# A change to a kernel

A Trainium2 kernel in raw Bass. Each change is traced through the code before it is run; then its result is given, and at the end why.

## The inputs

The reference program's inputs, by name, type and shape:

~~~text
x: float32 [4, 256, 256]
ctx_2048: float32 [4, 512, 256]
mask_Bx1xSxS2_ff0: float32 [4, 1, 256, 512]
mask_BxS2_bf1: bool [4, 512]
mask_BxS2_ik0: int32 [4, 512]
L0_xattn_ln1_scale: float32 [256]
L0_xattn_ln1_offset: float32 [256]
L0_xattn_wq1: float32 [256, 2048]
L0_xattn_bq1: float32 [2048]
L0_xattn_wk1: float32 [256, 2048]
L0_xattn_bk1: float32 [2048]
L0_xattn_wv1: float32 [256, 2048]
L0_xattn_bv1: float32 [2048]
L0_xattn_wo1: float32 [2048, 256]
L0_xattn_bo1: float32 [256]
L0_xattn_bias_k1: float32 [1, 1, 16, 128]
L0_xattn_bias_v1: float32 [1, 1, 16, 128]
L0_xattn_ln2_scale: float32 [256]
L0_xattn_ln2_offset: float32 [256]
L0_xattn_wq2: float32 [256, 2048]
L0_xattn_bq2: float32 [2048]
L0_xattn_wk2: float32 [256, 2048]
L0_xattn_bk2: float32 [2048]
L0_xattn_wv2: float32 [256, 2048]
L0_xattn_bv2: float32 [2048]
L0_xattn_wo2: float32 [2048, 256]
L0_xattn_bo2: float32 [256]
L0_xattn_bias_k2: float32 [1, 1, 16, 128]
L0_xattn_bias_v2: float32 [1, 1, 16, 128]
L0_xattn_ln_mlp_scale: float32 [256]
L0_xattn_ln_mlp_offset: float32 [256]
L0_xattn_w_fc1: float32 [256, 1024]
L0_xattn_b_fc1: float32 [1024]
L0_xattn_w_fc2: float32 [1024, 256]
L0_xattn_b_fc2: float32 [256]
L1_xattn_Wq: float32 [256, 256]
L1_xattn_bq: float32 [256]
L1_xattn_Wk: float32 [256, 64]
L1_xattn_bk: float32 [64]
L1_xattn_Wv: float32 [256, 64]
L1_xattn_bv: float32 [64]
L1_xattn_Wo: float32 [256, 256]
L1_xattn_bo: float32 [256]
L1_xattn_gamma: float32 [256]
L1_xattn_beta: float32 [256]
L2_xattn_Wq: float32 [256, 256]
L2_xattn_Wk: float32 [256, 256]
L2_xattn_Wv: float32 [256, 256]
L2_xattn_Wo: float32 [256, 256]
L2_xattn_ln_gamma: float32 [256]
L2_xattn_ln_beta: float32 [256]
L2_xattn_gate: float32 [1]
L3_xattn_q_w: float32 [256, 256]
L3_xattn_q_b: float32 [256]
L3_xattn_kv_w: float32 [256, 512]
L3_xattn_kv_b: float32 [512]
L3_xattn_out_w: float32 [256, 256]
L3_xattn_out_b: float32 [256]
L3_xattn_postnorm_w: float32 [256]
L3_xattn_mlp_w1: float32 [256, 1024]
L3_xattn_mlp_b1: float32 [1024]
L3_xattn_mlp_w2: float32 [1024, 256]
L3_xattn_mlp_b2: float32 [256]
~~~

## The kernel

This version passes the check below. Parts that the changes do not touch are left out, as marked.

~~~python
import numpy as np
import concourse.bass as bass
from concourse import mybir
from contextlib import ExitStack
FP32 = mybir.dt.float32
FP32R = mybir.dt.float32r
INT32 = mybir.dt.int32
UINT8 = mybir.dt.uint8
ALU = mybir.AluOpType
ACT = mybir.ActivationFunctionType
AX = mybir.AxisListType
P = 128
B, Q, S, D = 4, 256, 512, 256
# ... lines 14 to 16 left out
KD = D // P
QT = Q // P
# ... lines 19 to 45 left out
def semaphores(nc, ctx, prefix=""):
# ... lines 47 to 50 left out
    def make(name):
        taken.append(nc.alloc_semaphore(prefix + name))
# ... lines 53 to 57 left out
        sb = lambda n, s, d=FP32: ctx.enter_context(nc.sbuf_tensor(n, s, d))
        self.ident = sb("ident", [P, P])
        self.xs = sb("xs", [P, XT, D])
# ... lines 61 to 65 left out
def load_stage(nc, sh, x_dram, ctx_dram):
    CT = C // P
    with ExitStack() as ctx:
        sem = semaphores(nc, ctx)
# ... lines 70 to 128 left out
def attention0(nc, sh, packs, ln_cols, u_init, wq_dram, lk_dram, bq_lk_dram, passes=2, pairs=NP0):
    NC, NM = len(CHUNKS0), len(MIXES0)
# ... lines 131 to 141 left out
    with ExitStack() as ctx:
        sb = lambda n, s, d=FP32: ctx.enter_context(nc.sbuf_tensor(n, s, d))
        sem = semaphores(nc, ctx)
# ... lines 145 to 186 left out
        t_bank = lambda g: sh.one(3 + g % 2)
# ... lines 188 to 304 left out
        def _(pe):
# ... lines 306 to 364 left out
            def turn(it, g):
# ... lines 366 to 434 left out
        def _(act):
# ... lines 436 to 456 left out
            def exp(it, g):
# ... lines 458 to 464 left out
                act.activation(learned_e[:, at], lk_pair[:, b * QT + qt, hh:hh + 1], ACT.Exp, bias=neg_max[:, at],
                               scale=-1.0).then_inc(learned_e_ready, 1)
            def pt_high_part(it, g):
                u = g // 2
                act.wait_ge(turned, TILE1.after(it, g))
                if g % 2 == 0:
                    before = n_mix["mix", u - 2] if u >= 2 else n_mix["mix", u + 2 * B - 2] - NM
# ... lines 472 to 493 left out
            with act.Fori(0, passes) as a:
# ... lines 495 to 497 left out
                for k in range(KD):
                    act.wait_ge(h_turned, a * KD + k + 1)
                    act.activation(h_full[:, k, :].rearrange("p (h n) -> p h n", h=2), sh.bank[k][:], ACT.Identity,
                                   scale=lncol[:, 0, k:k + 1], bias=lncol[:, 1, k:k + 1]).then_inc(h_scaled, 1)
# ... lines 502 to 520 left out
        def _(dve):
# ... lines 522 to 553 left out
            def tile_max(it, g):
# ... lines 555 to 561 left out
                dve.tensor_tensor_reduce(out=junk[:, g % 2, :], in0=s_bank(g), in1=zeros[:].broadcast_to([P, S]),
                                         scale=-SC0, scalar=lk_pair[:, b * QT + qt, hh:hh + 1],
# ... lines 564 to 607 left out
            with dve.Fori(0, passes) as a:
# ... lines 609 to 630 left out
                for n, x in enumerate(EARLY0):
# ... lines 632 to 635 left out
                    for k, h in products[n::len(EARLY0)]:
                        part = slice(h * HD0, (h + 1) * HD0)
                        dve.tensor_tensor_reduce(out=wq_all[:, k, part], in0=wq_all[:, k, part], in1=lk_rows[:, part],
                                                 scale=1.0, scalar=0.0, op0=ALU.mult, op1=ALU.add,
                                                 accum_out=wq_lk[:, k, h:h + 1])
                dve.tensor_tensor_reduce(out=bq_lk[:, 0, :], in0=bq_lk[:, 0, :], in1=bq_lk[:, 1, :],
                                         scale=-SC0, scalar=0.0, op0=ALU.mult, op1=ALU.add,
# ... lines 643 to 655 left out
        self.name, self.NH, self.HD, self.KVH, self.SK, self.scale = name, heads, hd, kv_heads, keys, scale
# ... lines 657 to 663 left out
        self.KT = keys // P
# ... lines 665 to 681 left out
        last = 2 * self.UQ - 1
# ... lines 683 to 698 left out
def small_attention(nc, sh, L, k_src, weights, cols_dram, rows_dram, mask_dram, gate_dram, dest):
    HD, UQ, GT, KH, SK, KT, PW = L.HD, L.UQ, L.GT, L.KH, L.SK, L.KT, L.PW
# ... lines 701 to 709 left out
    with ExitStack() as ctx:
        sb = lambda n, s, d=FP32: ctx.enter_context(nc.sbuf_tensor(L.name + n, s, d))
        sem = semaphores(nc, ctx, L.name)
        w_raw = sb("w_raw", [P, KD, L.W])
        w_hi, w_lo = sb("w_hi", [P, KD, L.W], FP32R), sb("w_lo", [P, KD, L.W], FP32R)
        cols = sb("cols", [P, 4])
        rows = sb("rows", [P, L.KF + D])
        gate = sb("gate", [P, 1])
# ... lines 718 to 725 left out
        pt = sb("pt", [P, 2, 4, KT, P])
# ... lines 727 to 735 left out
        av_sb = sb("av_sb", [P, P])
        inv = sb("inv", [P, 4])
        attn, result = (w_raw[:, i, 0:QT * D].rearrange("p (t d) -> p t d", t=QT) for i in range(2))
        attn_hi, attn_lo = sb("attn_hi", [P, KD, Q], FP32R), sb("attn_lo", [P, KD, Q], FP32R)
# ... lines 740 to 864 left out
        def _(pe):
# ... lines 866 to 909 left out
            def turn(it, g):
# ... lines 911 to 974 left out
        def _(act):
# ... lines 976 to 996 left out
            def exp(it, g):
# ... lines 998 to 1000 left out
                act.activation(to, to, ACT.Exp, bias=at,
                               scale=-1.0).then_inc(exp_ready, 1)
# ... lines 1003 to 1044 left out
            if L is L2:
                act.wait_ge(small_loaded, NSM * 16)
                act.activation(gate[:], gate[:], ACT.Tanh).then_inc(gate_ready, 1)
# ... lines 1048 to 1058 left out
        def _(dve):
            def chunk(it, x, start=False):
# ... lines 1061 to 1064 left out
                if kind == "x":
                    dve.tensor_tensor(src[1][:, :, S:S + Q], c_bank.rearrange("p (k q) -> p k q", k=KD),
                                      src[0][:, :, S:S + Q].bitcast(FP32), ALU.subtract).then_inc(chunk_used, 1)
                elif kind == "q":
# ... lines 1069 to 1072 left out
                    dve.tensor_tensor(q_part[1][:], q_full[:], q_part[0][:].bitcast(FP32), ALU.subtract).then_inc(chunk_used, 1)
# ... lines 1074 to 1104 left out
            def mix(it, x):
                kind, j = x
                n = MIX.after(it, L.n_mix[x])
                if kind == "back":
                    dve.wait_ge(mix_done, n)
                    by_head = m_bank[:, 0:P].rearrange("p (h d) -> p h d", h=4)
                    dve.reciprocal(inv[:], by_head[:, :, HD]).then_inc(inv_ready, 1)
                    dve.wait_ge(inv_ready, it * halves + j + 1)
# ... lines 1113 to 1116 left out
                elif kind == "turn":
                    dve.wait_ge(attn_high, it + 1)
                    dve.tensor_tensor(attn_lo[:], m_bank.rearrange("p (k q) -> p k q", k=KD), attn_hi[:].bitcast(FP32),
                                      ALU.subtract).then_inc(mix_used, 1)
                elif kind == "out":
# ... lines 1122 to 1128 left out
                    dve.tensor_tensor(dest[:, at, :], result, sh.xs[:, at, :], ALU.add).then_inc(result_ready, 1)
# ... lines 1130 to 1153 left out
            for k in range(KD):
                for n in range(2):
                    dve.wait_ge(w_high, 2 * k + n + 1)
                    part = slice(n * (L.W // 2), (n + 1) * (L.W // 2))
                    dve.tensor_tensor(w_lo[:, k, part], w_raw[:, k, part], w_hi[:, k, part].bitcast(FP32), ALU.subtract)\
                       .then_inc(w_split, 1)
            dve.wait_ge(small_loaded, NSM * 16)
            if L is not L2:
                dve.memset(gate[:], 1.0).then_inc(gate_ready, 1)
            dve.wait_ge(gate_ready, 1)
            dve.tensor_scalar(cols[:, 0:2], cols[:, 0:2], L.scale, None, ALU.mult).then_inc(cols_ready, 1)
            for x in L.early:
                chunk(-1, x, start=True)
                if x[0] == "x" and key_mask:
                    dve.wait_ge(mask_loaded, 16)
                    dve.tensor_scalar(mask_bias[:], mask_raw[:], 0.0, -MASKED, ALU.is_equal, ALU.mult).then_inc(mask_row_steps, 1)
# ... lines 1170 to 1180 left out
class Masked:
    def __init__(self, name, keys, scale):
        self.name, self.SK, self.scale = name, keys, scale
        self.KT = keys // P
# ... lines 1185 to 1192 left out
        for b in range(B):
            order += [("q", b)] + [("k", b, kk, seg) for kk in range(KD) for seg in segs]
            order += [("v", b, c) for c in range(self.KT // 2)] + ([("x", b + 2)] if b + 2 < B else [])
# ... lines 1196 to 1200 left out
NH, HD, H8 = 16, 16, 8
ROWS_S, ROWS_T = 49, 51
NG = 4 * B
def key_masked_attention(nc, sh, L, k_src, weights, cols_dram, rows_dram, mask_dram, gate_dram, dest):
    SK, KT, U, NS, PW = L.SK, L.KT, L.U, L.NS, L.PW
    src_hi, src_lo = k_src
    gated = gate_dram is not None
    with ExitStack() as ctx:
        sb = lambda n, s, d=FP32: ctx.enter_context(nc.sbuf_tensor(L.name + n, s, d))
        sem = semaphores(nc, ctx, L.name)
        w_raw = sb("w_raw", [P, KD, L.W])
        w_hi, w_lo = sb("w_hi", [P, KD, L.W], FP32R), sb("w_lo", [P, KD, L.W], FP32R)
        cols = sb("cols", [P, 4])
        rows = sb("rows", [P, 2 * D])
        gate = sb("gate", [P, 1])
        x_t = [sb(f"x_t_{n}", [P, KD, T], FP32R) for n in ("hi", "lo")]
        q_full = sb("q_full", [P, KD, Q])
        q_part = [sb(f"q_{n}", [P, KD, Q], FP32R) for n in ("hi", "lo")]
        k_part = [sb(f"k_{n}", [P, KD, SK], FP32R) for n in ("hi", "lo")]
        q_stack = [sb(f"q_stack{i}", [P, 2, Q], FP32R) for i in range(4)]
# ... lines 1221 to 1227 stand in the diff
        mask_words = S // 4 if mask_dram.dtype == UINT8 else S
# ... lines 1229 to 1252 stand in the diff
        av_bank = sh.one(7)[:, 0:Q]
        s_pair = lambda n: sh.bank[n % 2][:]
        ring, ring_index = [], {}
        for G in range(NG + 4):
            for s in range(NS):
                if 0 <= G - 2 < NG:
                    ring.append(("st", G - 2, s))
                if s == 2 and 0 <= G - 1 < NG:
                    ring.append(("shift", G - 1))
                if s == 5 and 0 <= G - 3 < NG:
# ... lines 1263 to 1269 stand in the diff
        t_bank = lambda use: sh.one(4 + ring_index[use] % 3)
        back_bank = lambda G: t_bank(("back", G))[:, 0:2 * P]
        shift_bank = lambda G: t_bank(("shift", G))[0:8, 0:P]
        def bank_free(engine, use):
            n = ring_index[use]
            if n < 3:
                return
            before = ring[n - 3]
# ... lines 1278 to 1290 stand in the diff
        av_slots = {4 * u + 6: u for u in range(U)}
        def key_tile(b, t, n=1):
            if t * P < S:
                return [s[:, :, b * S + t * P:b * S + (t + n) * P] for s in (src_hi, src_lo)]
            at = b * Q + t * P - S
            return [s[:, :, at:at + n * P] for s in x_t]
        @block.sync
        def _(sp):
            def load_stacks(G):
                b, kk, h8 = G // 4, G // 2 % 2, G % 2 * 4
                if G % 4 == 0:
                    sp.wait_ge(q_stored, (b + 1) * 48)
                if G % 2 == 0:
                    sp.wait_ge(k_stored[kk], (b + 1) * 48 * len(L.segs))
                if G >= 4:
                    sp.wait_ge(st_done, (G - 3) * NS)
                for half in range(2):
# ... lines 1308 to 1310 left out
                    sp.dma_start(q_stack[G % 4][half * 64:half * 64 + 3 * HD, :, :].bitcast(FP32),
                                 q_rows[b, kk].rearrange("(r h) q -> r h q", h=H8)[:, at:at + 2, :]).then_inc(stack_loaded[G % 4], 16)
            def load_shift(G):
                sp.wait_ge(shift_ready, G + 1)
                for half in range(2):
                    for n in range(2):
                        row = half * 64 + ROWS_S + n
                        sp.dma_start(q_stack[G % 4][row:row + 1, :, :].bitcast(FP32),
                                     shift[n][half * 4:half * 4 + 4, :].bitcast(FP32)).then_inc(shift_loaded, 16)
            sp.dma_start(w_raw[:], weights.rearrange("(k p) w -> p k w", p=P)).then_inc(weights_loaded, 16)
            sp.dma_start(mask_raw, mask_dram).then_inc(mask_loaded, 16)
            sp.wait_ge(mask_ready, 2)
            for kk in range(KD):
                sp.dma_start(k_rows[:, kk, 3 * HD * H8:, :], mask_bias.broadcast_to([B, H8, SK])).then_inc(mask_stored, 16)
            sp.wait_ge(mask_stored, 32)
            sp.wait_ge(setup_done, 8)
            for b in range(B):
                sp.wait_ge(chunk_used, L.n_chunk["q", b] + 1)
                for r in range(3):
                    sp.dma_start(q_rows[b, :, r * P:(r + 1) * P, :].rearrange("k p q -> p k q"),
                                 q_part[r // 2][:].bitcast(FP32)).then_inc(q_stored, 16)
# ... lines 1332 to 1341 left out
            for G in range(NG):
                load_shift(G)
                if G + 3 < NG:
                    load_stacks(G + 3)
        @block.gpsimd
        def _(pool):
            def blank_values(b):
                pool.memset(values[:, b], 0.0).then_inc(values_blank, 1)
                pool.wait_ge(values_blank, 2 * b + 1)
                pool.memset(values[:, b, :, :, HD:HD + 1], 1.0).then_inc(values_blank, 1)
            pool.memset(mask_bias, 0.0).then_inc(mask_ready, 1)
            blank_values(0)
            for i in range(4):
                pool.memset(q_stack[i][:].bitcast(FP32), 1.0).then_inc(setup_done, 1)
# ... lines 1356 to 1365 stand in the diff
                kind, b = L.chunks[n][0:2]
                bank = sh.one(n % 8)
                if n >= 8:
                    pe.wait_ge(chunk_used, n - 7)
                if kind == "x":
                    for k in range(KD):
                        for t in range(QT):
                            last = pe.transpose(bank[:, k * Q + t * P:k * Q + (t + 1) * P],
                                                sh.xs[:, b * QT + t, k * P:(k + 1) * P], sh.ident[:])
                elif kind == "q":
                    pe.wait_ge(w_split, 4)
                    pe.wait_ge(chunk_used, L.n_chunk["x", b] + 1)
                    for half in range(KD):
                        at = slice(half * P, (half + 1) * P)
# ... lines 1380 to 1382 left out
                elif kind == "k":
                    kk, (_, key, width) = L.chunks[n][2:]
                    at = slice(D + kk * P, D + (kk + 1) * P)
# ... lines 1386 to 1388 left out
                else:
                    at = slice(2 * D, 3 * D)
# ... lines 1391 to 1396 left out
            def scores(G, i):
# ... lines 1398 to 1401 left out
                if L.parts == 1:
                    if n >= 2:
                        pe.wait_ge(max_done, n - 1)
                    for half in range(2):
                        at = slice(half * 64, half * 64 + ROWS_S)
                        pe.matmul(s_pair(n)[:, half, :], q_stack[G % 4][at, pair, qt * P:(qt + 1) * P],
                                  k_stack[G % 4][at, pair, :], start=True, stop=True).then_inc(scores_done, 1)
                else:
                    for half in range(2):
                        at = slice(half * 64, half * 64 + ROWS_S)
                        if n >= 1:
                            pe.wait_ge(max_done, 2 * n + half - 1)
# ... lines 1414 to 1416 left out
                        last.then_inc(scores_done, 1)
            def shift_rows(G):
                pe.wait_ge(max_done, (G + 1) * NSC)
                bank_free(pe, ("shift", G))
                pe.matmul(shift_bank(G), neg_max[:, G % 2, :], sh.ident[:], start=True, stop=True).then_inc(shift_turned, 1)
            def scores_turned(G, s):
                u, h = s // 4, head_order[s % 4]
                base, pair = pair_of(h)
                if s == 0:
                    pe.wait_ge(shift_loaded, (G + 1) * 64)
                bank_free(pe, ("st", G, s))
                rows_of = slice(base, base + ROWS_T)
                for k in range(2):
                    at = slice((2 * u + k) * P, (2 * u + k + 1) * P)
                    last = pe.matmul(t_bank(("st", G, s))[:, k * Q:(k + 1) * Q], k_stack[G % 4][rows_of, pair, at],
                                     q_stack[G % 4][rows_of, pair, :], start=True, stop=True)
                last.then_inc(st_done, 1)
            def av(G, i):
                pe.wait_ge(exp_done, G * NS + (i // 2 + 1) * 4)
                if i == 0 and G > 0:
# ... lines 1437 to 1443 stand in the diff
                bank_free(pe, ("back", G))
                for qt in range(QT):
                    last = pe.transpose(back_bank(G)[:, qt * P:(qt + 1) * P], av_sb[:, qt * P:(qt + 1) * P], sh.ident[:])
                last.then_inc(back_done, 1)
            def turn(b):
                pe.wait_ge(back_used, 4 * b + 4)
                bank_free(pe, ("turn", b))
                for k in range(KD):
                    for t in range(QT):
                        last = pe.transpose(t_bank(("turn", b))[:, k * Q + t * P:k * Q + (t + 1) * P],
                                            attn[:, t, k * P:(k + 1) * P], sh.ident[:])
                last.then_inc(turn_done, 1)
            def outward(b):
                pe.wait_ge(attn_ready, b + 1)
                bank_free(pe, ("out", b))
                at = slice(3 * D, 4 * D)
                for t in range(QT):
                    for k in range(KD):
                        last = mm3(pe, t_bank(("out", b))[:, t * D:(t + 1) * D],
                                   attn_hi[:, k, t * P:(t + 1) * P], attn_lo[:, k, t * P:(t + 1) * P],
                                   w_hi[:, k, at], w_lo[:, k, at], k == 0, k == KD - 1)
                last.then_inc(out_done, 1)
# ... lines 1466 to 1470 left out
            for G in range(NG + 4):
                for s in range(NS):
                    if 0 <= G - 2 < NG:
                        scores_turned(G - 2, s)
                    if G < NG and s in pair_slots:
                        scores(G, pair_slots[s])
                    for late in range(2):
                        if s + late * NS in av_slots and 0 <= G - 2 - late < NG:
                            for k in range(2):
                                av(G - 2 - late, 2 * av_slots[s + late * NS] + k)
                    if s == 2 and 0 <= G - 1 < NG:
                        shift_rows(G - 1)
                    if s == 5 and 0 <= G - 3 < NG:
# ... lines 1484 to 1490 stand in the diff
            def chunk(n):
                kind, b = L.chunks[n][0:2]
                bank = sh.one(n % 8)
                if kind != "v":
                    act.wait_ge(chunk_done, n + 1)
                if kind == "x":
                    act.activation(x_t[0][:, :, b * Q:(b + 1) * Q], bank.rearrange("p (k q) -> p k q", k=KD), ACT.Copy)\
                       .then_inc(chunk_high, 1)
                elif kind == "q":
# ... lines 1500 to 1503 left out
                    for half in range(KD):
                        last = act.activation(q_full[:, half, :], bank[:, half * Q:(half + 1) * Q], ACT.Identity,
                                              bias=cols[:, half:half + 1], scale=L.scale)
# ... lines 1507 to 1509 left out
                    if b >= 1:
                        act.wait_ge(k_stored[kk], b * 48 * len(L.segs))
                    act.activation(k_part[0][:, kk, key:key + width], bank[:, 0:width], ACT.Identity,
                                   bias=cols[:, 2 + kk:3 + kk]).then_inc(chunk_high, 1)
            def exp(G, s):
# ... lines 1515 to 1527 stand in the diff
            if gated:
                act.dma_start(gate[:], gate_dram.partition_broadcast(P)).then_inc(small_loaded, 16)
            act.wait_ge(weights_loaded, 16)
            for k in range(KD):
                for n in range(2):
                    part = slice(n * (L.W // 2), (n + 1) * (L.W // 2))
                    act.activation(w_hi[:, k, part], w_raw[:, k, part], ACT.Copy).then_inc(w_high, 1)
            if gated:
                act.wait_ge(small_loaded, NSM * 16)
                act.activation(gate[:], gate[:], ACT.Tanh).then_inc(gate_ready, 1)
            for n in range(N_CHUNKS):
# ... lines 1539 to 1565 stand in the diff
        def _(dve):
            def chunk(n):
                kind, b = L.chunks[n][0:2]
                bank = sh.one(n % 8)
                if kind == "v":
                    dve.wait_ge(chunk_done, n + 1)
                else:
                    dve.wait_ge(chunk_high, n_high[n])
                if kind == "x":
                    dve.tensor_tensor(x_t[1][:, :, b * Q:(b + 1) * Q], bank.rearrange("p (k q) -> p k q", k=KD),
                                      x_t[0][:, :, b * Q:(b + 1) * Q].bitcast(FP32), ALU.subtract).then_inc(chunk_used, 1)
                elif kind == "q":
                    if b >= 1:
                        dve.wait_ge(q_stored, b * 48)
                    dve.tensor_copy(q_part[0][:], q_full[:]).then_inc(q_high, 1)
                    dve.wait_ge(q_high, b + 1)
                    dve.tensor_tensor(q_part[1][:], q_full[:], q_part[0][:].bitcast(FP32), ALU.subtract).then_inc(chunk_used, 1)
                elif kind == "k":
                    kk, (_, key, width) = L.chunks[n][2:]
                    at = slice(key, key + width)
                    dve.scalar_tensor_tensor(k_part[1][:, kk, at], bank[:, 0:width], cols[:, 2 + kk:3 + kk],
                                             k_part[0][:, kk, at].bitcast(FP32), ALU.add, ALU.subtract).then_inc(chunk_used, 1)
                else:
                    dve.wait_ge(values_blank, 2 * b + 2)
                    t = 2 * L.chunks[n][2]
                    for i in range(2):
                        last = dve.tensor_tensor(values[:, b, t + i, :, 0:HD],
                                                 bank[:, i * D:(i + 1) * D].rearrange("p (h d) -> p h d", d=HD),
                                                 rows[:, 0:D].rearrange("p (h d) -> p h d", d=HD), ALU.add)
                    last.then_inc(chunk_used, 1)
            def maxima(G, i):
                pair, qt = i // 2, i % 2
                n = G * 4 + i
                if G >= 2 and i == 0:
                    dve.wait_ge(shift_turned, G - 1)
                to = neg_max[:, G % 2, :].rearrange("p (h t) -> p h t", h=2)[:, :, pair * 2 + qt]
                if L.parts == 1:
                    dve.wait_ge(scores_done, 2 * n + 2)
                    dve.tensor_reduce(to, s_pair(n), AX.X, ALU.max, negate=True).then_inc(max_done, 1)
                else:
                    for half in range(2):
                        dve.wait_ge(scores_done, 2 * n + half + 1)
                        dve.tensor_reduce(to[:, half:half + 1], sh.bank[half][:, :, 0:PW], AX.XY, ALU.max, negate=True)\
                           .then_inc(max_done, 1)
            for k in range(KD):
                for n in range(2):
                    dve.wait_ge(w_high, 2 * k + n + 1)
                    part = slice(n * (L.W // 2), (n + 1) * (L.W // 2))
                    dve.tensor_tensor(w_lo[:, k, part], w_raw[:, k, part], w_hi[:, k, part].bitcast(FP32), ALU.subtract)\
                       .then_inc(w_split, 1)
            dve.wait_ge(mask_loaded, 16)
            dve.wait_ge(mask_ready, 1)
            dve.tensor_scalar(mask_bias[:, 0, 0:S], mask_raw, 0.0, -MASKED, ALU.is_equal, ALU.mult).then_inc(mask_ready, 1)
            dve.wait_ge(small_loaded, NSM * 16)
            if not gated:
                dve.memset(gate[:], 1.0).then_inc(gate_ready, 1)
            dve.wait_ge(gate_ready, 1)
            dve.tensor_scalar(cols[:, 0:2], cols[:, 0:2], L.scale, None, ALU.mult).then_inc(cols_ready, 1)
            for n in range(N_CHUNKS):
                chunk(n)
            pair_slots = {0: 0, 2: 1, 4: 2, 6: 3} if L.parts == 1 else {0: 0, 3: 1, 6: 2, 9: 3}
            for G in range(NG + 4):
# ... lines 1628 to 1671 stand in the diff
    for i, t in enumerate(tiles):
        dve.wait_ge(stats_done, i + 1)
        dve.bn_aggr(mv[:, t, :], stats[:, t, :]).then_inc(mv_ready, 1)
def norm_stream_and_context(nc, sh, rows_dram, ctx_dram, cols_dram, out_hi, out_lo):
    CT = C // P
    with ExitStack() as ctx:
        sb = lambda n, s, d=FP32: ctx.enter_context(nc.sbuf_tensor("n2" + n, s, d))
        sem = semaphores(nc, ctx, "n2")
        rows = sb("rows", [P, 2 * D])
        x_stats, x_mv = sb("x_stats", [P, XT, 6]), sb("x_mv", [P, XT, 2])
        x_var, x_root, x_rstd, x_newton = (sb("x_" + n, [P, XT]) for n in ("var", "root", "rstd", "newton"))
        (rows_loaded, x_stats_done, x_mv_ready, x_var_ready, x_root_ready, x_rstd_steps, x_normed, x_scaled_pool,
         x_scaled_dve) = map(sem, ("rows_loaded x_stats_done x_mv_ready x_var_ready x_root_ready x_rstd_steps x_normed "
                                   "x_scaled_pool x_scaled_dve").split())
# ... lines 1686 to 1690 left out
        cols_loaded, stats_done, mv_ready, var_ready, root_ready, rstd_steps, normed, turned, scaled, high, split = map(
            sem, "cols_loaded stats_done mv_ready var_ready root_ready rstd_steps normed turned scaled high split".split())
        ctx_loaded = [sem(f"ctx_loaded{b}") for b in range(B)]
        block = ctx.enter_context(nc.Block())
        @block.sync
        def _(sp):
            sp.dma_start(rows[:], rows_dram.partition_broadcast(P)).then_inc(rows_loaded, 16)
# ... lines 1698 to 1711 left out
        def _(act):
# ... lines 1713 to 1719 left out
            for n in range(B * KD):
                act.wait_ge(turned, n + 1)
                if n >= 2:
                    act.wait_ge(split, n - 1)
# ... lines 1724 to 1727 left out
        def _(pool):
            pool.wait_ge(rows_loaded, 16)
            for t in range(1, XT, 2):
                pool.wait_ge(x_normed, t + 1)
                pool.tensor_tensor(sh.xs[:, t, :], sh.xs[:, t, :], rows[:, 0:D], ALU.mult).then_inc(x_scaled_pool, 1)
                pool.wait_ge(x_scaled_pool, t // 2 + 1)
                pool.tensor_tensor(sh.xs[:, t, :], sh.xs[:, t, :], rows[:, D:2 * D], ALU.add)
            for n in range(B * KD):
                b, k = n // KD, n % KD
                pool.wait_ge(high, n + 1)
                pool.tensor_tensor(out_lo[:, k, b * S:(b + 1) * S], full[:, n % 2, :],
                                   out_hi[:, k, b * S:(b + 1) * S].bitcast(FP32), ALU.subtract).then_inc(split, 1)
        @block.vector
        def _(dve):
            token_stats(dve, sh.xs, range(XT), x_stats, x_mv, x_stats_done, x_mv_ready)
            dve.wait_ge(x_mv_ready, XT)
            dve.tensor_scalar(x_var[:], x_mv[:, :, 1], 1e-6, None, ALU.add).then_inc(x_var_ready, 1)
            dve.wait_ge(x_root_ready, 1)
            inverse_root(dve, x_rstd_steps, 0, x_rstd[:], x_var[:], x_root[:], x_newton[:])
            for t in range(XT):
                dve.tensor_scalar(sh.xs[:, t, :], sh.xs[:, t, :], x_mv[:, t, 0:1], x_rstd[:, t:t + 1],
                                  ALU.subtract, ALU.mult).then_inc(x_normed, 1)
            for b in range(B):
# ... lines 1751 to 1758 left out
                dve.tensor_scalar(var[:, at], mv[:, at, 1], 1e-5, None, ALU.add).then_inc(var_ready, 1)
            for b in range(B):
# ... lines 1761 to 1763 left out
                for t in range(b * ST, (b + 1) * ST):
                    dve.tensor_scalar(ctok[:, t, :], ctok[:, t, :], mv[:, t, 0:1], rstd[:, t:t + 1],
                                      ALU.subtract, ALU.mult).then_inc(normed, 1)
# ... lines 1767 to 1772 left out
            for t in range(0, XT, 2):
                dve.tensor_tensor(sh.xs[:, t, :], sh.xs[:, t, :], rows[:, 0:D], ALU.mult).then_inc(x_scaled_dve, 1)
# ... lines 1775 to 1779 left out
def mlp(nc, sh, name, tokens, gelu, rms, eps, w1_dram, w2_dram, cols_dram, b2_dram, out_dram=None):
    HT = T // 2
    with ExitStack() as ctx:
        sb = lambda n, s, d=FP32: ctx.enter_context(nc.sbuf_tensor(name + n, s, d))
        sem = semaphores(nc, ctx, name)
# ... lines 1785 to 1798 left out
        (w1_loaded, w2_loaded, small_loaded, w_high, w_split, stats_done, mv_ready, var_steps, var_ready, root_ready, rstd_steps, normed,
         turned, scaled, h_high, h_split, up_done, gelu_done, a_high, a_split, down_done, added, out_stored) = map(sem, names.split())
# ... lines 1801 to 1818 left out
        def _(pool):
            for i in range(8):
                pool.wait_ge(w_high, i + 1)
                pool.tensor_tensor(parts[1][i], raw[i], parts[0][i].bitcast(FP32), ALU.subtract).then_inc(w_split, 1)
        @block.tensor
        def _(pe):
# ... lines 1825 to 1830 left out
            pe.wait_ge(w_split, 4)
# ... lines 1832 to 1840 left out
            def down(half, t):
# ... lines 1842 to 1844 left out
                if n == 0:
                    pe.wait_ge(w_split, 8)
# ... lines 1847 to 1989 left out
def build(nc, ins, out):
    with ExitStack() as ctx:
        sh = Shared(nc, ctx)
# ... lines 1993 to 1997 left out
        with ExitStack() as of_layer2:
            normed = [of_layer2.enter_context(nc.sbuf_tensor(f"normed_{n}", [P, KD, C], FP32R)) for n in ("hi", "lo")]
# ... lines 2000 to 2018 left out
~~~

## The check

Each version is built for the chip and then run in the instruction-level simulator with its race detector on. The run must end, and the outputs must be finite and agree with the reference within bounds. A version can fail by a data race, a semaphore race, a deadlock, NaN or inf, wrong values, a read of memory that it has not written, or a refusal by the build. The simulator fills memory that was never written with NaN and refuses most reads of bytes that still belong to an earlier tile. The race detector takes semaphore waits and drains, with what follows from them, as order. Queue order serves between TensorE's matmuls and transposes, except in the row-tile case below; on another engine it does not order a compute instruction's write after an earlier compute instruction's read, whatever the distance. It also counts as data races, when nothing orders them, two engines on one PSUM bank and 32-partition quadrant, reads included; two matmuls from different row tiles of one tiling mode into one bank and quadrant; and two Pool instructions in which different Q7 cores both read or both write the same 16 partitions, the cores being counted from each operand's start partition. A wait on an engine's compute instruction covers its earlier compute instructions. Most reads of SBUF or PSUM bytes last written under another tensor's name are refused, padding included.

## Change 1, to the kernel above

~~~diff
--- before.py
+++ after.py
@@ -1221,7 +1221,7 @@
         k_stack = [sb(f"k_stack{i}", [P, 2, SK], FP32R) for i in range(4)]
         values = sb("values", [P, B, KT, NH, 32])
         pt = [sb(f"pt{i}", [P, 4, 2, Q]) for i in range(2)]
-        pt.append(w_raw[:].rearrange("p k w -> p (k w)").rearrange("p (h s q) -> p h s q", h=4, s=2))
+        scratch = w_raw[:].rearrange("p k w -> p (k w)")
         late = sb("late", [P, 3 * D])
         attn, av_sb = late[:, 0:QT * D].rearrange("p (t d) -> p t d", t=QT), late[:, QT * D:QT * D + Q]
         mask_bias = late[0:B, 0:SK].rearrange("b (o k) -> b o k", o=1)
@@ -1229,24 +1229,28 @@
         mask_raw = pt[0][0:B, :, :, :].rearrange("b h s q -> b (h s q)")[:, 0:mask_words].bitcast(mask_dram.dtype)
         neg_max = sb("neg_max", [P, 2, 8])
         shift = [s[0:8, 0, 0:P] for s in x_t]
+        shift_full = scratch[0:8, 3 * D:3 * D + P]
+        back_sb = scratch[:, 2 * D:2 * D + QT * P].rearrange("p (t q) -> p t q", t=QT)
         inv = sb("inv", [P, QT, 4])
         result = q_full
+        attn_full = scratch[:, 0:KD * Q].rearrange("p (k q) -> p k q", k=KD)
         attn_hi, attn_lo = q_part
         q_rows = nc.dram_tensor(L.name + "_q_rows", (B, KD, 3 * HD * H8, Q), FP32).ap()
         k_rows = nc.dram_tensor(L.name + "_k_rows", (B, KD, ROWS_S * H8, SK), FP32).ap()
         names = ("weights_loaded small_loaded mask_loaded mask_ready mask_stored w_high w_split setup_done values_blank cols_ready gate_ready "
                  "chunk_done chunk_high chunk_used q_high q_stored k_stored0 k_stored1 "
-                 "stack_loaded0 stack_loaded1 stack_loaded2 stack_loaded3 scores_done max_done shift_turned shift_high shift_ready shift_loaded "
-                 "st_done exp_done av_done av_copied back_done inv_ready back_used turn_done attn_high attn_ready out_done out_used result_ready")
+                 "stack_loaded0 stack_loaded1 stack_loaded2 stack_loaded3 scores_done max_done shift_turned shift_high shift_copied shift_ready shift_loaded "
+                 "st_done exp_done av_done av_copied back_done back_copied inv_ready back_used turn_done turn_copied attn_high attn_ready out_done out_copied result_steps result_ready")
         (weights_loaded, small_loaded, mask_loaded, mask_ready, mask_stored, w_high, w_split, setup_done, values_blank, cols_ready, gate_ready,
          chunk_done, chunk_high, chunk_used, q_high, q_stored, k_stored0, k_stored1,
-         stack_loaded0, stack_loaded1, stack_loaded2, stack_loaded3, scores_done, max_done, shift_turned, shift_high, shift_ready, shift_loaded,
-         st_done, exp_done, av_done, av_copied, back_done, inv_ready, back_used, turn_done, attn_high, attn_ready, out_done, out_used,
-         result_ready) = map(sem, names.split())
+         stack_loaded0, stack_loaded1, stack_loaded2, stack_loaded3, scores_done, max_done, shift_turned, shift_high, shift_copied, shift_ready, shift_loaded,
+         st_done, exp_done, av_done, av_copied, back_done, back_copied, inv_ready, back_used, turn_done, turn_copied, attn_high, attn_ready, out_done, out_copied,
+         result_steps, result_ready) = map(sem, names.split())
         k_stored = (k_stored0, k_stored1)
         stack_loaded = (stack_loaded0, stack_loaded1, stack_loaded2, stack_loaded3)
         block = ctx.enter_context(nc.Block())
         N_CHUNKS = len(L.chunks)
+        OUT_SLOT = 5
         n_high = [sum(x[0] != "v" for x in L.chunks[:n + 1]) for n in range(N_CHUNKS)]
         NSM = 2 + gated
         NSC = 8 // (1 if L.parts == 2 else 2)
@@ -1263,7 +1267,7 @@
                     ring.append(("back", G - 3))
                 if s == NS - 1 and 0 <= G - 3 < NG and (G - 3) % 4 == 3:
                     ring.append(("turn", (G - 3) // 4))
-                if s == 3 and 0 <= G - 4 < NG and (G - 4) % 4 == 3:
+                if s == OUT_SLOT and 0 <= G - 4 < NG and (G - 4) % 4 == 3:
                     ring.append(("out", (G - 4) // 4))
         for n, use in enumerate(ring):
             ring_index[use] = n
@@ -1278,13 +1282,13 @@
             if before[0] == "st":
                 engine.wait_ge(exp_done, before[1] * NS + before[2] + 1)
             elif before[0] == "shift":
-                engine.wait_ge(shift_ready, before[1] + 1)
+                engine.wait_ge(shift_copied, before[1] + 1)
             elif before[0] == "back":
-                engine.wait_ge(back_used, before[1] + 1)
+                engine.wait_ge(back_copied, before[1] + 1)
             elif before[0] == "turn":
-                engine.wait_ge(attn_ready, before[1] + 1)
+                engine.wait_ge(turn_copied, before[1] + 1)
             else:
-                engine.wait_ge(out_used, before[1] + 1)
+                engine.wait_ge(out_copied, before[1] + 1)
         head_order = (0, 2, 1, 3)
         pair_of = lambda h: (h // 2 * 64, h % 2)
         unit = lambda G, u: G * U + u
@@ -1356,10 +1360,43 @@
                 pool.memset(k_stack[i][:].bitcast(FP32), 1.0).then_inc(setup_done, 1)
             for b in range(1, B):
                 blank_values(b)
-            for b in range(B):
-                pool.wait_ge(out_used, b + 1)
-                at = slice(b * QT, (b + 1) * QT)
-                pool.tensor_tensor(dest[:, at, :], result[:], sh.xs[:, at, :], ALU.add).then_inc(result_ready, 1)
+            for G in range(NG + 4):
+                if 0 <= G - 4 < NG and (G - 4) % 4 == 3:
+                    b = (G - 4) // 4
+                    pool.wait_ge(turn_copied, b + 1)
+                    if b:
+                        pool.wait_ge(out_done, b)
+                    else:
+                        pool.wait_ge(q_stored, B * 48)
+                    pool.tensor_copy(attn_hi[:], attn_full).then_inc(attn_high, 1)
+                    pool.wait_ge(attn_high, b + 1)
+                    pool.tensor_tensor(attn_lo[:], attn_full, attn_hi[:].bitcast(FP32), ALU.subtract).then_inc(attn_ready, 1)
+                if 0 <= G - 1 < NG:
+                    pool.wait_ge(shift_copied, G)
+                    if G > 1:
+                        pool.wait_ge(shift_loaded, (G - 1) * 64)
+                    pool.tensor_tensor(shift[1], shift_full, shift[0].bitcast(FP32), ALU.subtract).then_inc(shift_ready, 1)
+                if 0 <= G - 3 < NG:
+                    done = G - 3
+                    pool.wait_ge(inv_ready, done + 1)
+                    if done == 0:
+                        pool.wait_ge(mask_stored, 32)
+                    if done % 4 == 0 and done:
+                        pool.wait_ge(turn_done, done // 4)
+                    at = done % 4 * 4 * HD
+                    for t in range(QT):
+                        last = pool.tensor_tensor(attn[:, t, at:at + 4 * HD].rearrange("p (h d) -> p h d", h=4),
+                                                  back_sb[:, t, :].rearrange("p (h d) -> p h d", h=4)[:, :, 0:HD],
+                                                  inv[:, t, :].rearrange("p (h o) -> p h o", o=1).broadcast_to([P, 4, HD]), ALU.mult)
+                    last.then_inc(back_used, 1)
+                if 0 <= G - 4 < NG and (G - 4) % 4 == 3:
+                    b = (G - 4) // 4
+                    at = slice(b * QT, (b + 1) * QT)
+                    pool.wait_ge(out_copied, b + 1)
+                    for t in range(QT):
+                        pool.tensor_tensor(result[:, t, :], result[:, t, :], rows[:, D:2 * D], ALU.add).then_inc(result_steps, 1)
+                    pool.wait_ge(result_steps, (b + 1) * QT)
+                    pool.tensor_tensor(dest[:, at, :], result[:], sh.xs[:, at, :], ALU.add).then_inc(result_ready, 1)
         @block.tensor
         def _(pe):
             def chunk(n):
@@ -1437,7 +1474,7 @@
                     pe.wait_ge(av_copied, G)
                 for h in range(4):
                     last = pe.matmul(av_bank[h * 32:(h + 1) * 32, :], values[:, G // 4, i, G % 4 * 4 + h, :],
-                                     pt[unit(G, i // 2) % 3][:, h, i % 2, :], start=i == 0, stop=i == KT - 1)
+                                     pt[unit(G, i // 2) % 2][:, h, i % 2, :], start=i == 0, stop=i == KT - 1)
                 last.then_inc(av_done, 1)
             def back(G):
                 pe.wait_ge(av_copied, G + 1)
@@ -1484,7 +1521,7 @@
                         back(G - 3)
                     if s == NS - 1 and 0 <= G - 3 < NG and (G - 3) % 4 == 3:
                         turn((G - 3) // 4)
-                    if s == 3 and 0 <= G - 4 < NG and (G - 4) % 4 == 3:
+                    if s == OUT_SLOT and 0 <= G - 4 < NG and (G - 4) % 4 == 3:
                         outward((G - 4) // 4)
         @block.scalar
         def _(act):
@@ -1515,13 +1552,11 @@
                 u, h = s // 4, head_order[s % 4]
                 act.wait_ge(st_done, G * NS + s + 1)
                 n = unit(G, u)
-                if n >= 3:
-                    act.wait_ge(av_done, (n - 2) * 2)
+                if n >= 2:
+                    act.wait_ge(av_done, (n - 1) * 2)
                 if n == 0:
                     act.wait_ge(mask_ready, 2)
-                if n == 2:
-                    act.wait_ge(w_split, 4)
-                act.activation(pt[n % 3][:, h, :, :], t_bank(("st", G, s)).rearrange("p (s q) -> p s q", s=2), ACT.Exp)\
+                act.activation(pt[n % 2][:, h, :, :], t_bank(("st", G, s)).rearrange("p (s q) -> p s q", s=2), ACT.Exp)\
                    .then_inc(exp_done, 1)
             act.dma_start(cols[:], cols_dram).then_inc(small_loaded, 16)
             act.dma_start(rows[:], rows_dram.partition_broadcast(P)).then_inc(small_loaded, 16)
@@ -1539,27 +1574,34 @@
                 chunk(n)
             for G in range(NG + 4):
                 for s in range(NS):
-                    if s == 4 and 0 <= G - 3 < NG:
-                        act.wait_ge(av_done, (G - 2) * KT)
-                        if G - 3 > 0:
-                            act.wait_ge(back_done, G - 3)
-                        else:
-                            act.wait_ge(mask_stored, 32)
-                        act.activation(av_sb, av_bank, ACT.Copy).then_inc(av_copied, 1)
                     if s == 3 and 0 <= G - 1 < NG:
                         act.wait_ge(shift_turned, G)
                         if G > 1:
                             act.wait_ge(shift_loaded, (G - 1) * 64)
                         act.activation(shift[0], shift_bank(G - 1), ACT.Copy).then_inc(shift_high, 1)
+                        if G > 1:
+                            act.wait_ge(shift_ready, G - 1)
+                        act.wait_ge(shift_high, G)
+                        act.activation(shift_full, shift_bank(G - 1), ACT.Copy).then_inc(shift_copied, 1)
+                    if s == 6 and 0 <= G - 3 < NG:
+                        act.wait_ge(back_done, G - 2)
+                        if G - 3 > 0:
+                            act.wait_ge(back_used, G - 3)
+                        act.activation(back_sb, back_bank(G - 3).rearrange("p (t q) -> p t q", t=QT), ACT.Copy).then_inc(back_copied, 1)
                     if s == 0 and 0 <= G - 4 < NG and (G - 4) % 4 == 3:
                         b = (G - 4) // 4
                         act.wait_ge(turn_done, b + 1)
                         if b:
-                            act.wait_ge(out_done, b)
-                        else:
-                            act.wait_ge(q_stored, B * 48)
-                        act.activation(attn_hi[:], t_bank(("turn", b)).rearrange("p (k q) -> p k q", k=KD), ACT.Copy)\
-                           .then_inc(attn_high, 1)
+                            act.wait_ge(attn_ready, b)
+                        act.activation(attn_full, t_bank(("turn", b)).rearrange("p (k q) -> p k q", k=KD), ACT.Copy)\
+                           .then_inc(turn_copied, 1)
+                    if s == OUT_SLOT + 1 and 0 <= G - 4 < NG and (G - 4) % 4 == 3:
+                        b = (G - 4) // 4
+                        act.wait_ge(out_done, b + 1)
+                        if b:
+                            act.wait_ge(result_ready, b)
+                        act.activation(result[:], t_bank(("out", b)).rearrange("p (t d) -> p t d", t=QT), ACT.Copy,
+                                       scale=gate[:]).then_inc(out_copied, 1)
                     if 0 <= G - 2 < NG:
                         exp(G - 2, s)
         @block.vector
@@ -1628,44 +1670,20 @@
                 for s in range(NS):
                     if G < NG and s in pair_slots:
                         maxima(G, pair_slots[s])
-                    if s == 3 and 0 <= G - 1 < NG:
-                        dve.wait_ge(shift_high, G)
-                        if G > 1:
-                            dve.wait_ge(shift_loaded, (G - 1) * 64)
-                        dve.tensor_tensor(shift[1], shift_bank(G - 1), shift[0].bitcast(FP32), ALU.subtract).then_inc(shift_ready, 1)
-                    if s == 6 and 0 <= G - 3 < NG:
+                    if s == 4 and 0 <= G - 3 < NG:
+                        dve.wait_ge(av_done, (G - 2) * KT)
+                        if G - 3 > 0:
+                            dve.wait_ge(back_done, G - 3)
+                        else:
+                            dve.wait_ge(mask_stored, 32)
+                        dve.tensor_copy(av_sb, av_bank).then_inc(av_copied, 1)
+                    if s == 7 and 0 <= G - 3 < NG:
                         done = G - 3
-                        dve.wait_ge(back_done, done + 1)
-                        by_head = back_bank(done).rearrange("p (t h d) -> p t h d", t=QT, h=4)
-                        if done % 4 == 0 and done:
-                            dve.wait_ge(turn_done, done // 4)
-                        if not done:
-                            dve.wait_ge(mask_stored, 32)
+                        dve.wait_ge(back_copied, done + 1)
+                        by_head = back_sb.rearrange("p t (h d) -> p t h d", h=4)
+                        if done:
+                            dve.wait_ge(back_used, done)
                         dve.reciprocal(inv[:], by_head[:, :, :, HD]).then_inc(inv_ready, 1)
-                        dve.wait_ge(inv_ready, done + 1)
-                        at = done % 4 * 4 * HD
-                        for t in range(QT):
-                            last = dve.tensor_tensor(attn[:, t, at:at + 4 * HD].rearrange("p (h d) -> p h d", h=4), by_head[:, t, :, 0:HD],
-                                                     inv[:, t, :].rearrange("p (h o) -> p h o", o=1).broadcast_to([P, 4, HD]), ALU.mult)
-                        last.then_inc(back_used, 1)
-                    if s == 1 and 0 <= G - 4 < NG and (G - 4) % 4 == 3:
-                        b = (G - 4) // 4
-                        dve.wait_ge(attn_high, b + 1)
-                        if b:
-                            dve.wait_ge(out_done, b)
-                        else:
-                            dve.wait_ge(q_stored, B * 48)
-                        dve.tensor_tensor(attn_lo[:], t_bank(("turn", b)).rearrange("p (k q) -> p k q", k=KD),
-                                          attn_hi[:].bitcast(FP32), ALU.subtract).then_inc(attn_ready, 1)
-                    if s == 5 and 0 <= G - 4 < NG and (G - 4) % 4 == 3:
-                        b = (G - 4) // 4
-                        dve.wait_ge(out_done, b + 1)
-                        if b:
-                            dve.wait_ge(result_ready, b)
-                        for t in range(QT):
-                            last = dve.scalar_tensor_tensor(result[:, t, :], t_bank(("out", b))[:, t * D:(t + 1) * D], gate[:],
-                                                            rows[:, D:2 * D], ALU.mult, ALU.add)
-                        last.then_inc(out_used, 1)
 def token_stats(dve, tokens, tiles, stats, mv, stats_done, mv_ready):
     for t in tiles:
         dve.bn_stats(stats[:, t, :], tokens[:, t, :]).then_inc(stats_done, 1)
~~~

### Trace

1. Hunks in order.
 - `pt` drops from three buffers to two. `scratch` now names the flat view of `w_raw`.
 - New views: `attn_full` (columns 0:512), `back_sb` (512:768), `shift_full` (rows 0:8, columns 768:896). Semaphores added: `shift_copied`, `back_copied`, `turn_copied`, `out_copied`, `result_steps`. `out_used` goes. `OUT_SLOT = 5`.
 - The ring places "out" at slot 5; `bank_free` waits on the `*_copied` semaphores.
 - Pool gains a G loop: attention split, shift low part, normalisation, result.
 - PE: `pt[... % 2]`, and `outward` at slot 5.
 - ACT: `exp` uses two buffers; the `av_sb` copy leaves; copies of shift, back, turn and out banks arrive.
 - DVE: keeps maxima, takes the `av_bank` copy, and takes reciprocals from `back_sb`.

2. Views and space. The old `pt` view "p (h s q)" with h=4, s=2, q=256 needs KD*W = 2048, so W = 1024 and 896 columns fit. The three views are disjoint. No SBUF tensor is added. Semaphores grow by four, but the total taken cannot be formed from the printed lines. All views are of `w_raw`, so no name changes.

3. Does anything still read `w_raw` when ACT first writes scratch? The first write is `shift_full` at G=1, s=3, after `act.wait_ge(shift_turned, 1)`. PE's `shift_rows(0)` waits `max_done >= NSC`; DVE issued those maxima after its four `w_lo` subtractions, which waited on `w_high` 1..4. Both readers of `w_raw` are therefore covered, ACT's own earlier reads too. The deleted `w_split` wait served only the removed third `pt`.

4. Two `pt` buffers. Unit m is filled in ring slots 4m..4m+3, and PE runs its `av` at 4m+6. Unit m+2 starts at 4m+8. For n=2, `av_done >= 2` means unit 0's two tiles; for n=5 it is 8, that is units 0 to 3. Each wait is for exactly unit n-2, and PE issues that `av` two slots earlier. The `av` of i=0 waits `av_copied >= G`; DVE makes that copy at s=4 of iteration G+2, before slot 6, and the last `av` of G-1 falls at s=2 of the same iteration. There is no cycle there.

5. Shift chain. ACT writes `shift[0]` at G after `shift_loaded >= (G-1)*64`. For G=2 that is `load_shift(0)`, which itself waited `shift_ready >= 1`, so Pool's earlier read of `shift[0]` is covered even though the direct `shift_ready` wait comes later. `shift_full` is rewritten after `shift_ready >= G-1`. Pool writes `shift[1]` after the same `shift_loaded` value, so the DMA has read the old row. At G=16, 15 loads (960) are required, and SP reached those earlier. PE may reuse the bank after `shift_copied`, which follows both ACT reads. `x_t` was last read by chunk matmuls, earlier on PE than `shift_turned`.

6. Back chain. DVE at G=3, s=4 waits `av_done >= KT` and `mask_stored >= 32` before writing `av_sb`; at G=4 it waits `back_done >= 1`. PE `back(0)` waits `av_copied >= 1`. ACT at s=6 waits `back_done`, and from G=4 `back_used >= 1`, before overwriting `back_sb`. Does that cover DVE's read of `back_sb`? Pool incremented `back_used` after `inv_ready`, which the reciprocal increments, so it does. `inv` is rewritten after `back_used >= done`. Pool's `attn` writes at done=4 wait `turn_done >= 1`, and at done=0 `mask_stored >= 32`. Pool operands are all SBUF, shapes [P,4,16].

7. Turn and split. `turn(0)` sits at G=6, s=NS-1, waiting `back_used >= 4`; Pool gives that in iteration 6, after DVE's slot 7 reciprocal, which needs ACT's slot 6 copy. None of those waits on `turn`. ACT at G=7, s=0 writes `attn_full`; for b=1 it waits `attn_ready >= 1`, after Pool's last read. Pool's `attn_hi` write for b=0 waits `q_stored >= 192`, the stores from `q_part`; for b=1 it waits `out_done >= 1`. The `attn_high` wait orders Pool's write to its own next read. Every Pool operand starts on partition 0, so cores keep their own partitions.

8. Out at G=7. PE order at slot 5 is `st5`, `back(4)`, `outward(0)`, matching the ring's append order. The ring is st3, st4, st5, back, out, st6, st7. Out reuses st4's bank, freed by exp 4; st7 reuses st5's or back's place: counting three back from st7 gives back, waiting `back_copied >= 5`, and st6 gives st5. ACT at s=6 copies back, then out, then runs exp 6, so of PE the two copies need only slot 5. `outward` needs `attn_ready >= 1`, made by Pool at the head of iteration 7, before its shift and back steps. At the tail G=19, out is three after st7 of G=17, whose exp precedes.

9. Turn's bank: the sequence is back, st6, st7, turn, st0, st1, st2, so st2 waits `turn_copied`, made by ACT at s=0 before exp 0. It closes.

10. Could Pool's order stall ACT? Iteration 7 on Pool is split, shift 7, back 4, result 0. ACT's s=3 wait `shift_ready >= 6` was met in Pool iteration 6; its s=6 `back_used >= 4` too. Iteration 8 on Pool waits behind `out_copied >= 1`, given at ACT's s=6 of iteration 7. PE's st0 of iteration 8 waits `shift_loaded >= 448`, from shift 7, ahead of back on Pool. Forward progress holds.

11. Result and operands. `result` is `q_full`; ACT's next write waits `result_ready >= b`. Pool adds `rows`, then waits `result_steps >= (b+1)*2` before reading. `rows` and `gate` reach Pool and ACT through DVE's `small_loaded` and `gate_ready` waits and the maxima. The formula gate*out + row is kept. `scale=gate[:]` is a [P,1] operand, which the Trainium skill's ScalarE page allows in an ACTIVATE; whether the builder takes it with `Copy` as with `Identity` is not printed. Pool's `tensor_copy` to FP32R replaces ACT's copy; if its rounding differed, `attn_lo` is computed from the stored high part.

12. PSUM sharing. Banks 4 to 6 are now read only by ACT in the main loop, bank 7 only by DVE, and 0 and 1 by DVE, with PE rewriting each after its reader's semaphore. Chunk readers of those banks precede `max_done`.

13. Weighing: no fault is found. The riskiest new access is ACT overwriting `back_sb` while DVE and Pool read it, closed by `act.wait_ge(back_used, G - 3)`. The residue is `Copy` with a pointer scale and Pool's FP32R rounding. The version is expected to pass.

Verdict before the run: it passes the check (chance of passing: 82 in 100).

### Result

The version passed the check. It also gave the right result on a Trainium2 chip.

## Why change 1 passed

A near version was refused by the build:

~~~text
AssertionError: ran out of SBUF while allocating tensor l3shift_full (dt.float32[8, 128]); need 512B, have 224B (base=229120, top=229344)
  line 2034, in kernel: build(nc, ins, out)
  line 2022, in build: key_masked_attention(nc, sh, M3, (sh.ctx_hi, sh.ctx_lo), ins["l3_w"], ins["l3_cols"], ins["l3_rows"], ins["l3_mask"],
  line 1232, in key_masked_attention: shift_full = sb("shift_full", [8, P])
  line 1209, in <lambda>: sb = lambda n, s, d=FP32: ctx.enter_context(nc.sbuf_tensor(L.name + n, s, d))
~~~

From that version to this one (the hunks that bear on the fault; 6 others are left out):

~~~diff
--- before.py
+++ after.py
@@ -1222,5 +1222,5 @@
         values = sb("values", [P, B, KT, NH, 32])
         pt = [sb(f"pt{i}", [P, 4, 2, Q]) for i in range(2)]
-        pt.append(w_raw[:].rearrange("p k w -> p (k w)").rearrange("p (h s q) -> p h s q", h=4, s=2))
+        scratch = w_raw[:].rearrange("p k w -> p (k w)")
         late = sb("late", [P, 3 * D])
         attn, av_sb = late[:, 0:QT * D].rearrange("p (t d) -> p t d", t=QT), late[:, QT * D:QT * D + Q]
@@ -1230,9 +1230,9 @@
         neg_max = sb("neg_max", [P, 2, 8])
         shift = [s[0:8, 0, 0:P] for s in x_t]
-        shift_full = sb("shift_full", [8, P])
-        back_sb = sb("back_sb", [P, QT, P])
+        shift_full = scratch[0:8, 3 * D:3 * D + P]
+        back_sb = scratch[:, 2 * D:2 * D + QT * P].rearrange("p (t q) -> p t q", t=QT)
         inv = sb("inv", [P, QT, 4])
         result = q_full
-        attn_full = sb("attn_full", [P, KD, Q])
+        attn_full = scratch[:, 0:KD * Q].rearrange("p (k q) -> p k q", k=KD)
         attn_hi, attn_lo = q_part
         q_rows = nc.dram_tensor(L.name + "_q_rows", (B, KD, 3 * HD * H8, Q), FP32).ap()
@@ -1473,5 +1475,5 @@
                 for h in range(4):
                     last = pe.matmul(av_bank[h * 32:(h + 1) * 32, :], values[:, G // 4, i, G % 4 * 4 + h, :],
-                                     pt[unit(G, i // 2) % 3][:, h, i % 2, :], start=i == 0, stop=i == KT - 1)
+                                     pt[unit(G, i // 2) % 2][:, h, i % 2, :], start=i == 0, stop=i == KT - 1)
                 last.then_inc(av_done, 1)
             def back(G):
@@ -1551,11 +1553,9 @@
                 act.wait_ge(st_done, G * NS + s + 1)
                 n = unit(G, u)
-                if n >= 3:
-                    act.wait_ge(av_done, (n - 2) * 2)
+                if n >= 2:
+                    act.wait_ge(av_done, (n - 1) * 2)
                 if n == 0:
                     act.wait_ge(mask_ready, 2)
-                if n == 2:
-                    act.wait_ge(w_split, 4)
-                act.activation(pt[n % 3][:, h, :, :], t_bank(("st", G, s)).rearrange("p (s q) -> p s q", s=2), ACT.Exp)\
+                act.activation(pt[n % 2][:, h, :, :], t_bank(("st", G, s)).rearrange("p (s q) -> p s q", s=2), ACT.Exp)\
                    .then_inc(exp_done, 1)
             act.dma_start(cols[:], cols_dram).then_inc(small_loaded, 16)
~~~

The change could most easily have broken on SBUF space. The near version allocated three new buffers. Its message stops at the first, `shift_full = sb("shift_full", [8, P])`: "need 512B, have 224B". The message shows that 8 rows still cost a full 128 × 4 = 512 bytes per partition. `back_sb` would have needed another 1024 and `attn_full` 2048, 3584 bytes in all.

This version takes all three from `scratch = w_raw[:].rearrange("p k w -> p (k w)")`: columns 0:512, 512:768 and 768:896 of 2048. No SBUF tensor is added.

`w_raw` had a second user: it was the third `pt` buffer. That view is removed, `exp` writes `pt[n % 2]`, `av` reads `pt[unit(G, i // 2) % 2]`, and the reuse wait tightens to `if n >= 2: act.wait_ge(av_done, (n - 1) * 2)`, which covers units 0 to n-2. Views over a third `pt` still in use would likely have raced or given wrong values (not run).

The weight reads of `w_raw` end before scratch is written. ACT's first write follows `shift_turned`, PE's `shift_rows` waits `max_done`, and DVE issues its maxima after the `w_lo` subtractions.

The space rule comes from the message; the ordering comes from the code.

The trace in hindsight. Step 2 decided it: the three views are disjoint, W = 1024, and no SBUF tensor is added. Steps 3 and 4 closed the two old users of `w_raw`, the weight split and the third `pt`.

Step 12's "0 and 1" are indices of `sh.bank`, each used with `[:, half, :]`, so likely four PSUM banks; the shape is not printed. Steps 8 and 9 take NS as 8, which is not printed, but the bank counting there holds for a larger NS, with the last slot's st in place of st7 before turn and at the tail. Step 5's last reads of `x_t` rest partly on left-out matmul lines.

The pass settles step 11's doubts: the build takes `ACT.Copy` with `scale=gate[:]`, and Pool's copy to FP32R stays within bounds. The chip run also gave the right result.

To carry over. When a change adds staging buffers to a kernel whose SBUF is nearly full, count the bytes per partition, including those of tiles with few rows. Where views of an old tensor replace them, check that its other users are retired or ordered before the first write.
